# A change to a kernel

A Trainium2 kernel in raw Bass. Each change is traced through the code before it is run; then its result is given, and at the end why.

## The inputs

From the reference program:

~~~python
kernel_name = 'mk_gnn_resnorm_d2_gnn_r32_d7b6f4'
~~~

The reference program's inputs, by name, type and shape:

~~~text
x: float32 [3125, 64]
src: int32 [100000]
dst: int32 [100000]
edge_attr_16: float32 [100000, 16]
L0_gnn_W_att: float32 [64, 16]
L0_gnn_W_i: float32 [64, 64]
L0_gnn_b_i: float32 [64]
L0_gnn_W_j: float32 [64, 64]
L0_gnn_b_j: float32 [64]
L0_gnn_W_v: float32 [64, 64]
L0_gnn_b_v: float32 [64]
L0_gnn_res_dense_W: float32 [3, 64, 64]
L0_gnn_res_dense_b: float32 [3, 64]
L0_gnn_res_res_W: float32 [3, 64, 64]
L0_gnn_res_res_b: float32 [3, 64]
L0_gnn_gate: float32 [64]
L1_gnn_l1_wq: float32 [64, 128]
L1_gnn_l1_bq: float32 [128]
L1_gnn_l1_wk: float32 [64, 128]
L1_gnn_l1_bk: float32 [128]
L1_gnn_l1_wv: float32 [64, 128]
L1_gnn_l1_bv: float32 [128]
L1_gnn_l1_ws: float32 [64, 64]
L1_gnn_l1_bs: float32 [64]
L1_gnn_l2_wq: float32 [64, 128]
L1_gnn_l2_bq: float32 [128]
L1_gnn_l2_wk: float32 [64, 128]
L1_gnn_l2_bk: float32 [128]
L1_gnn_l2_wv: float32 [64, 128]
L1_gnn_l2_bv: float32 [128]
L1_gnn_l2_ws: float32 [64, 64]
L1_gnn_l2_bs: float32 [64]
~~~

## The kernel

This version passes the check below. Parts that the changes do not touch are left out, as marked.

~~~python
from contextlib import ExitStack
import concourse.bass as bass
from concourse import mybir
N = 3125
E = 100000
F = 64
R = 16
P = 125
NT = N // P
G = 8
# ... lines 11 to 19 stand in the diff
NC = 13
BLK = 2
MW = -(-N // (NC * BLK))
D = BLK * MW
ND = NC * D
QKN = 11
QC = ND // QKN
# ... lines 27 to 33 stand in the diff
LOG_LAG = 3
HI = 5
LO = N // HI
LOW = LO + 7
PIECES = 3
# ... lines 39 to 44 stand in the diff
EXP_LN_SET = 6
VW = F + 1
ATT = NC * NT
def build(nc, x, src, dst, edge_attr, W_att, W_i, b_i, W_j, b_j, W_v, b_v, rd_W, rd_b, rr_W, rr_b, gate,
          wq1, bq1, wk1, bk1, wv1, bv1, ws1, bs1, wq2, bq2, wk2, bk2, wv2, bv2, ws2, bs2, out):
    f32 = mybir.dt.float32
    f16 = mybir.dt.float16
    bf16 = mybir.dt.bfloat16
    i32 = mybir.dt.int32
    ALU = mybir.AluOpType
    ACT = mybir.ActivationFunctionType
    AX = mybir.AxisListType.X
    layers = [(wq1, bq1, wk1, bk1, wv1, bv1, ws1, bs1), (wq2, bq2, wk2, bk2, wv2, bv2, ws2, bs2)]
    xj_dram = nc.dram_tensor("xj_rows", [N, F], f32, kind="Internal").ap()
    cnt_dram = nc.dram_tensor("edge_counts", [128 * FILLS * FILL, 1], f32, kind="Internal").ap()
    cnt_fills = cnt_dram.rearrange("(p a b) o -> p a (b o)", p=128, a=FILLS)
    cnt_rows = cnt_dram[0:N * ND, :].rearrange("(t p d) o -> p t (d o)", p=P, t=NT)
    log_dram = nc.dram_tensor("log_counts", [NT, P, ND], f32, kind="Internal").ap()
    ctx = ExitStack()
    with ctx:
        ctx.enter_context(nc.allow_non_contiguous_dma(reason="short bias columns"))
        def sb(name, cols, dt=f32):
            return ctx.enter_context(nc.sbuf_tensor(name, [128, cols], dt))
        sems = {}
        def sem(name):
            if name not in sems:
                sems[name] = ctx.enter_context(nc.semaphore(name))
            return sems[name]
        T = sb("scores", 2 * NT * HEADS * D)
        Xt = sb("x_nodes", (NT + 1) * F)
        X1t = sb("x1_nodes", NT * F)
        Ht = sb("h_nodes", NT * F)
        SKt = sb("skip_nodes", NT * F)
        hTt = sb("h_features", ND)
        qTt = sb("q_features", ND)
        kTt = sb("k_features", ND)
        Vt = sb("v_nodes", NT * HEADS * VW)
        O1t = sb("attended1", ND)
        Rt = sb("running_max", HEADS * D)
        MBt = sb("max_of_targets", HEADS * D)
        CL = sb("counts_and_logs", 2 * RING * D)
        qct = sb("q_chunk", HEADS * D)
        WL = sb("layer_weights", 2 * (128 + 128 + 192))
# ... lines 88 to 94 stand in the diff
        PS = ctx.enter_context(nc.psum_tensor("PS", [128, 8, 512], f32))
        def grid(t, a, off=0, b=None, parts=128):
            return t[0:parts, off:off + a * b].rearrange("p (a b) -> p a b", b=b)
        X = Xt[0:P, :].rearrange("p (j h f) -> p j h f", h=2, f=F)
        X1 = grid(X1t, NT, 0, F, P)
        H = grid(Ht, NT, 0, F, P)
        SK = grid(SKt, NT, 0, F, P)
        BD = grid(SKt, 9, 0, 128)
        BDraw = grid(T, 9, 0, 128)
        xT2 = O1t[:, 0:HC]
        M = kTt[:, 0:HC]
        Z = qTt[:, 0:HC]
        LG = Vt[:, 0:HC]
        XA = hTt[:, 0:HC]
# ... lines 109 to 115 stand in the diff
        def taken(n):
            o = take(n)
# ... lines 118 to 139 stand in the diff
        src_i = taken(EJ).bitcast(i32)
# ... lines 141 to 147 stand in the diff
        assert at[0] <= 2 * NT * HEADS * D, at[0]
        srcf_all, dstf_all = cnt_all, trash_all
# ... lines 150 to 165 stand in the diff
        Tt = T[0:P, :].rearrange("p (b i h d) -> p b i h d", b=2, i=NT, h=HEADS)
        RM = Rt[0:P, :].rearrange("p (h d) -> p h d", h=HEADS)
        MB = MBt[0:P, :].rearrange("p (h d) -> p h d", h=HEADS)
        Cb = [CL[0:P, r * D:(r + 1) * D] for r in range(RING)]
        Lb = [CL[0:P, (RING + r) * D:(RING + r + 1) * D] for r in range(RING)]
        hT = hTt[:, :]
# ... lines 172 to 178 stand in the diff
        att4 = T[0:P, 5000:5000 + NT * HEADS * F].rearrange("p (t h c) -> p t h c", t=NT, h=HEADS)
        lnsum, lnvar = T[0:P, 9000:9000 + NT], T[0:P, 9100:9100 + NT]
        lnsq = grid(T, NT, 10000, F, P)
        def wq_(l):
            return WL[:, l * 448:l * 448 + 128]
        def wk_(l):
            return WL[:, l * 448 + 128:l * 448 + 256]
        def wv_(l):
            return WL[:, l * 448 + 256:l * 448 + 448]
        pairs = [PS[:, 0:3, 0:500], PS[:, 3:4, 0:P]]
        block_at = [PS[:, j // 4, (j % 4) * P:(j % 4 + 1) * P] for j in range(HALF)]
        node_at = [PS[0:P, j // 4, (j % 4) * 128:(j % 4 + 1) * 128] for j in range(HALF)]
        score_ring = [PS[0:P, r, 0:HEADS * D] for r in range(BANKS)]
        lin5 = PS[:, 0:5, 0:LC]
        def qk_bank(n):
            return PS[:, n % BANKS, 0:QC]
        def product(stage, a):
            return PS[:, (5 * stage + a) % 8, 0:LC]
        def cols(v, a):
            return v[:, a * LC:(a + 1) * LC]
# ... lines 199 to 209 stand in the diff
            for i, w in enumerate((W_i, W_j, W_v)):
                eng.dma_start(BDraw[q, i, q], w).then_inc(sem("weights_loaded"), 16)
            for i, w in ((3, rd_W), (6, rr_W)):
                eng.dma_start(BDraw[q, i:i + 3, q], w.rearrange("k g f -> g k f")).then_inc(sem("weights_loaded"), 16)
            for i, b in enumerate((b_i, b_j, b_v, gate)):
                eng.dma_start(BC[q, i:i + 1], b.rearrange("(f o) -> f o", o=1)).then_inc(sem("weights_loaded"), 16)
            for i, b in ((4, rd_b), (7, rr_b)):
                eng.dma_start(BC[q, i:i + 3], b.rearrange("k f -> f k")).then_inc(sem("weights_loaded"), 16)
        block = ctx.enter_context(nc.Block())
# ... lines 219 to 252 stand in the diff
                    for r in range(RING):
                        sp.wait_ge(sem(f"log_stored{r}"), 16 * ATT // RING)
                def settled():
                    sp.sem_inc(sem("sync_waited"), 1)
                def load(c, i):
                    n = l * ATT + c * NT + i
                    r = i % RING
                    if not (isinstance(n, int) and n < RING):
                        sp.wait_ge(sem("scored"), n - RING + 1)
                        settled()
                        if l == 0:
                            sp.wait_ge(sem(f"log_stored{r}"), 16 * (NT // RING) * c + 16 * (i // RING))
                        settled()
                    src_rows = log_dram.rearrange("t p d -> p t d") if l else cnt_rows
                    sp.dma_start(Cb[r], src_rows[:, i, bass.ds(c * D, D)]).then_inc(sem(f"count_loaded{r}"), 16)
                def store(c, i):
                    n = l * ATT + c * NT + i
                    sp.wait_ge(sem("masked"), n + 1)
                    settled()
                    sp.dma_start(log_dram[i, :, bass.ds(c * D, D)], Cb[i % RING]).then_inc(sem(f"log_stored{i % RING}"), 16)
                def chunk(c):
                    for i in range(NT + 3):
                        if i < NT:
                            load(c, i)
                        if l == 0 and i >= 3:
                            store(c, i - 3)
                chunk(0)
                with sp.Fori(1, NC) as c:
                    chunk(c)
            sp.wait_ge(sem("result_ready"), 1)
            sp.dma_start(out.rearrange("(t p) f -> p t f", p=P), H).then_inc(sem("stored"), 16)
            sp.wait_ge(sem("stored"), 16)
# ... lines 285 to 292 stand in the diff
                                    pattern=[[-1, 128]], channel_multiplier=1).then_inc(sem("ident_ready"), 1)
            nc.gpsimd.memset(WL[:, :], 0.0).then_inc(sem("weights_cleared"), 1)
# ... lines 295 to 305 stand in the diff
                pool.indirect_dma_start(gx[u][:, s * F:(s + 1) * F], None, xj_dram,
# ... lines 307 to 314 stand in the diff
            def group(g, u, scatters):
                pool.wait_ge(sem("targets_staged"), g + 1)
# ... lines 317 to 327 stand in the diff
            with pool.Fori(BEHIND // 2, NG // 2) as k:
                for u in range(2):
                    group(2 * k + u, u, True)
            pool.wait_ge(sem("indexed"), 2 * NG)
            for h in range(NG - BEHIND, NG):
                for s in range(G):
                    scatter(h, s, cidx_all[:, h * G:(h + 1) * G], cnt_all[:, h * G:(h + 1) * G])
            for l in range(2):
                if l:
                    pool.wait_ge(sem("att_block"), 9 * l)
                    nc.gpsimd.memset(hTt[F:F + 1, :], 1.0).then_inc(sem("hT_cleared"), 1)
                def shift(c, b, i):
# ... lines 340 to 342 left out
                with pool.Fori(0, NC // 2) as k:
# ... lines 344 to 349 left out
        def _(act):
# ... lines 351 to 375 left out
            ssp(xT2)
            act.wait_ge(sem("bd_in_psum"), 1)
            nc.scalar.activation(BD[:, 0:8, :].rearrange("p (a b) c -> p a (b c)", a=2), PS[:, 4:6, :], ACT.Copy).then_inc(sem("bd_ready"), 1)
            nc.scalar.activation(BD[:, 8, :], PS[:, 6, 0:128], ACT.Copy).then_inc(sem("bd_ready"), 1)
            act.wait_ge(sem("watt_in_psum"), 1)
            nc.scalar.activation(WattT, PS[0:R, 7, 0:F], ACT.Copy).then_inc(sem("wattT_copied"), 1)
            lin_bias(1)
            ssp(Z)
            act.wait_ge(sem("xj_in_psum"), 1)
            for h in range(2):
                nc.scalar.activation(XJn[:, HALF * h:HALF * h + 12, :].rearrange("p (a b) f -> p a b f", a=3),
                                     PS[0:P, 0:3, :].rearrange("p a (b h f) -> p a b h f", h=2, f=F)[:, :, :, h, :],
# ... lines 388 to 394 stand in the diff
                act.dma_start(Wblk[R * j:R * j + R, F * j:F * j + F], WattT).then_inc(sem("wblk_ready"), 16)
            lin_bias(0)
            ssp(Z)
            def copy_fT(g):
                act.wait_ge(sem("fT_in_psum"), g + 1)
                act.wait_ge(sem("g_in_psum"), g)
                nc.scalar.activation(fT, PS[:, 7, 0:EP], ACT.Copy).then_inc(sem("fT_copied"), 1)
            def edge_group(g, last):
                act.wait_ge(sem("messages"), g + 1)
                nc.scalar.activation(pieces[:, 0, :], msg, ACT.Copy).then_inc(sem("piece1"), 1)
                act.wait_ge(sem("left1"), g + 1)
                nc.scalar.activation(pieces[:, 1, :], left, ACT.Copy).then_inc(sem("piece2"), 1)
                if not last:
# ... lines 408 to 411 left out
            with act.Fori(1, NG // 2 - 1) as k:
                for u in range(2):
                    edge_group(2 * k + u, False)
            for u in range(2):
                edge_group(NG - 2 + u, u == 1)
# ... lines 417 to 430 left out
            for h in range(2):
                nc.scalar.activation(H[:, HALF * h:HALF * h + 12, :].rearrange("p (a b) f -> p a b f", a=3),
                                     PS[0:P, 0:3, :].rearrange("p a (b h f) -> p a b h f", h=2, f=F)[:, :, :, h, :],
                                     ACT.Copy).then_inc(sem("y_nodes"), 1)
            nc.scalar.activation(H[:, 12, :], PS[0:P, 3, 0:F], ACT.Copy).then_inc(sem("y_nodes"), 1)
# ... lines 436 to 442 left out
            for l in range(2):
                act.wait_ge(sem("hT_cleared"), 2 * (l + 1))
                for b in range(7):
                    n = min(4, NT - 4 * b)
                    act.wait_ge(sem("h_block"), 7 * l + b + 1)
                    nc.scalar.activation(hT[0:F, 4 * b * P:(4 * b + n) * P], PS[0:F, b, 0:n * P], ACT.Copy
# ... lines 449 to 452 left out
                def values(b):
                    n = min(2, NT - 2 * b)
                    act.wait_ge(sem("v_in_psum"), 13 * l + b + 1)
                    pv = PS[0:P, 6 + b % 2, 0:n * 192].rearrange("p (t c) -> p t c", t=n)
                    for h in range(HEADS):
                        nc.scalar.activation(V[:, 2 * b:2 * b + n, h, 0:F], pv[:, :, F * h:F * h + F], ACT.Copy).then_inc(sem("v_copied"), 1)
                    nc.scalar.activation(SK[:, 2 * b:2 * b + n, :], pv[:, :, 128:192], ACT.Copy).then_inc(sem("v_copied"), 1)
                def logs(c, i):
                    n = c * NT + i
                    act.wait_ge(sem(f"count_loaded{i % RING}"), 16 * (NT // RING) * c + 16 * (i // RING + 1))
                    if not (isinstance(n, int) and n < RING):
# ... lines 464 to 467 left out
                def exps(c, b, i):
                    if isinstance(c, int) and c == NC - 1:
# ... lines 470 to 476 left out
                def copy_q(c):
                    if not (isinstance(c, int) and l == 0 and c == 0):
                        act.wait_ge(sem("scores_in_psum"), l * ATT + c * NT)
                    for h in range(HEADS):
                        nc.scalar.activation(qc[F * h:F * h + F, h * D:h * D + D], qT[F * h:F * h + F, bass.ds(c * D, D)], ACT.Copy
                                             ).then_inc(sem("qc_ready"), 1)
                def stage(c, b, first, last):
                    if not last and l == 0:
                        for i in range(LOG_LAG):
                            logs(c, i)
                    if not first:
                        act.wait_ge(sem("max_in_psum"), l * NC + c)
                        nc.scalar.activation(MB, PS[0:P, 7, 0:HEADS * D].rearrange("p (h d) -> p h d", h=HEADS), ACT.Copy).then_inc(sem("max_spread"), 1)
                    for i in range(NT):
                        if not first:
                            exps(c - 1, 1 - b, i)
                        if not last and l == 0 and i + LOG_LAG < NT:
                            logs(c, i + LOG_LAG)
                        if first and i % 2 == 0:
                            values(i // 2)
                    if not last and not (isinstance(c, int) and c == NC - 1):
                        copy_q(c + 1)
                    if not first:
                        act.wait_ge(sem("weighted_sums"), l * ATT + c * NT)
                        for h in range(HEADS):
                            nc.scalar.activation(AO[h][:, bass.ds((c - 1) * D, D)], PS[0:VW, 6, h * D:(h + 1) * D], ACT.Copy
# ... lines 503 to 509 left out
                with act.Fori(0, NC // 2 - 1) as k:
# ... lines 511 to 515 left out
                for b in range(9):
                    n = min(3, NT - 3 * b)
                    act.wait_ge(sem("att_block"), 9 * l + b + 1)
                    nc.scalar.activation(NDn[:, 3 * b:3 * b + n].rearrange("p t h c -> p (t h c)"), PS[0:P, b % 6, 0:n * HEADS * VW], ACT.Copy
# ... lines 520 to 522 left out
        def _(dve):
            ssp_n, lin_n = [0], [0]
            def ssp(z, dest):
                ssp_n[0] += 1
                dve.wait_ge(sem("ssp_ln"), ssp_n[0])
                nc.vector.scalar_tensor_tensor(dest, z, 0.0, LG, ALU.max, ALU.add).then_inc(sem("ssp_done"), 1)
            chain = [0]
            def link(ins):
                chain[0] += 1
                ins.then_inc(sem("vector_chain"), 1)
                dve.wait_ge(sem("vector_chain"), chain[0])
            nc.vector.memset(qc, 0.0).then_inc(sem("qc_zeroed"), 1)
            nc.vector.memset(halfc[:, :], 0.5).then_inc(sem("half_set"), 1)
            nc.vector.memset(X[:, HALF - 1, 1, :], 0.0).then_inc(sem("pad_zeroed"), 1)
            dve.wait_ge(sem("ident_ready"), 1)
            nc.vector.tensor_copy(identh[:, :], ident[:, :]).then_inc(sem("ident16_ready"), 1)
            nc.vector.tensor_scalar(identk[:, :], ident[:, :], float(ND), None, ALU.mult).then_inc(sem("ident16_ready"), 1)
            for k in range(HI):
                nc.vector.memset(hi_k[:, k, :], float(k)).then_inc(sem("hi_numbers"), 1)
            dve.wait_ge(sem("trash_iota"), 1)
            link(nc.vector.tensor_copy(trash, trash_i))
            dve.wait_ge(sem("iota_set"), 1)
            nc.vector.tensor_copy(iota_h, iota_i).then_inc(sem("iota_ready"), 1)
            dve.wait_ge(sem("low_ready"), 1)
            nc.vector.tensor_copy(lowh, low).then_inc(sem("low16_ready"), 1)
            def prepare_edges():
                dve.wait_ge(sem("edges_loaded"), 64)
                nc.vector.tensor_scalar(srch_all, src_i, float(-KC), None, ALU.add).then_inc(sem("edges_ready"), 1)
                nc.vector.tensor_scalar(dsth_all, dst_i, float(-KC), None, ALU.add).then_inc(sem("edges_ready"), 1)
                nc.vector.tensor_copy(dstf_all, dst_i).then_inc(sem("vector_chain"), 1)
                chain[0] += 1
                link(nc.vector.tensor_copy(srcf_all, src_i))
                nc.vector.scalar_tensor_tensor(key_all, srcf_all, float(ND), dstf_all, ALU.mult, ALU.add).then_inc(sem("vector_chain"), 1)
                chain[0] += 1
                link(nc.vector.tensor_scalar(hi_all, srcf_all, float(LO), None, ALU.is_ge))
# ... lines 558 to 564 stand in the diff
                nc.vector.tensor_copy(dcur[u], dst_i[:, bass.ds(g * G, G)]).then_inc(sem("targets_staged"), 1)
            def stage_counts(h, u, first):
                if not first:
                    dve.wait_ge(sem("count_added"), 16 * G * (h - 1))
                nc.vector.tensor_copy(cidx[u], cidx_all[:, bass.ds(h * G, G)]).then_inc(sem("counts_staged"), 1)
                nc.vector.tensor_copy(cnt[u], cnt_all[:, bass.ds(h * G, G)]).then_inc(sem("counts_staged"), 1)
            def stage_keys(g):
# ... lines 572 to 592 stand in the diff
                if not first:
                    dve.wait_ge(sem("tile_summed"), G * (g - 1) + s + 1)
                nc.vector.tensor_scalar(onehot[:, s, :], iota_h, los[:, s:s + 1], None, ALU.is_equal).then_inc(sem("low_matched"), 1)
            def compute(g, u, k, first, counts, last):
                sl = bass.ds(g * G, G)
                nc.vector.tensor_copy(los, lo_all[:, sl]).then_inc(sem("rows_staged"), 1)
                nc.vector.tensor_tensor(hi_is, hi_all[:, sl].unsqueeze(1).to_broadcast([EP, HI, G]), hi_k, ALU.is_equal
                                        ).then_inc(sem("rows_staged"), 1)
                dve.wait_ge(sem(f"gathered{u}"), 16 * G * (k + 1))
                dve.wait_ge(sem("g_in_psum"), g + 1)
                nc.vector.tensor_tensor(msg, gx[u], PS[:, 6, :], ALU.mult).then_inc(sem("messages"), 1)
                if not last:
                    stage_targets(g + 2, u)
                dve.wait_ge(sem("rows_staged"), 2 * g + 2)
                for s in range(4):
                    match_low(g, s, first)
                dve.wait_ge(sem("messages"), g + 1)
                dve.wait_ge(sem("piece1"), g + 1)
                nc.vector.tensor_tensor(left, msg, pieces[:, 0, :], ALU.subtract).then_inc(sem("left1"), 1)
                for s in range(4, G):
                    match_low(g, s, first)
                dve.wait_ge(sem("left1"), g + 1)
                dve.wait_ge(sem("piece2"), g + 1)
                nc.vector.tensor_tensor(pieces[:, 2, :], left, pieces[:, 1, :], ALU.subtract).then_inc(sem("piece3"), 1)
                dve.wait_ge(sem("piece3"), g + 1)
                for s in range(G):
                    for k in range(HI):
                        nc.vector.tensor_scalar(spread[:, s, :, k, :], pieces[:, :, s * F:(s + 1) * F], hi_is[:, k, s:s + 1], None, ALU.mult
                                                ).then_inc(sem("tile_spread"), 1)
                if counts is not None:
                    stage_counts(g + 2 - BEHIND, u, counts)
# ... lines 624 to 634 left out
            def edge_group(g, u, k, first=False, counts=None, last=False, end=False):
                if not end:
                    stage_keys(g + 1)
                compute(g, u, k, first, counts, last)
                if not end:
                    dedupe(g + 1)
            for g in range(BEHIND):
                edge_group(g, g % 2, g // 2, g == 0, None if g < BEHIND - 2 else g == BEHIND - 2)
            with dve.Fori(BEHIND // 2, NG // 2 - 1) as k:
                for u in range(2):
                    edge_group(2 * k + u, u, k, counts=False)
            for u in range(2):
                edge_group(NG - 2 + u, u, NG // 2 - 1, last=True, end=u == 1)
            dve.wait_ge(sem("tile_summed"), G * NG)
            nc.vector.memset(AGG[:, HALF - 1, 1, :], 0.0).then_inc(sem("pad_zeroed"), 1)
            copies = 0
            for b in range(HI):
                for h in range(2):
                    his = [k for k in range(HI) if (HI * k + b >= HALF) == h]
                    j = HI * his[0] + b - HALF * h
# ... lines 655 to 661 left out
            nc.vector.tensor_tensor(M[:, 0:1500].rearrange("p (a b) -> p a b", a=3), M[:, 0:1500].rearrange("p (a b) -> p a b", a=3),
                                    pairs[0], ALU.add).then_inc(sem("m_part"), 1)
            nc.vector.tensor_tensor(M[:, 1500:HC], M[:, 1500:HC], PS[:, 3, 0:P], ALU.add).then_inc(sem("m_part"), 1)
            dve.wait_ge(sem("m_part"), 2)
            dve.sem_inc(sem("m_updated"), 1)
            for k in range(3):
                for a in range(5):
                    dve.wait_ge(sem("product_done"), 10 * k + a + 1)
                    nc.vector.tensor_scalar(cols(Z, a), product(2 * k, a), BC[:, 4 + k:5 + k], None, ALU.add
                                            ).then_inc(sem("block_biased"), 1)
                for a in range(5):
                    dve.wait_ge(sem("block_ln"), 5 * k + a + 1)
                    nc.vector.scalar_tensor_tensor(cols(XA, a), cols(Z, a), 0.0, cols(LG, a), ALU.max, ALU.add).then_inc(sem("block_ssp"), 1)
                for a in range(5):
                    dve.wait_ge(sem("product_done"), 10 * k + 5 + a + 1)
                    nc.vector.scalar_tensor_tensor(cols(M, a), product(2 * k + 1, a), BC[:, 7 + k:8 + k], cols(M, a), ALU.add, ALU.add
                                                   ).then_inc(sem("residual_added"), 1)
            for a in range(5):
                dve.wait_ge(sem("block_ln"), 15 + a + 1)
                nc.vector.scalar_tensor_tensor(cols(XA, a), cols(M, a), 0.0, cols(LG, a), ALU.max, ALU.add).then_inc(sem("block_ssp"), 1)
            for a in range(5):
                dve.wait_ge(sem("product_done"), 30 + a + 1)
                nc.vector.scalar_tensor_tensor(cols(Z, a), cols(xT2, a), BC[:, 3:4], product(6, a), ALU.mult, ALU.add
                                               ).then_inc(sem("gated"), 1)
            for a in range(5):
                dve.wait_ge(sem("gated"), a + 1)
                nc.vector.scalar_tensor_tensor(cols(Z, a), cols(Z, a), BC[:, 2:3], cols(xT2, a), ALU.add, ALU.add
                                               ).then_inc(sem("y_ready"), 1)
            def layernorm(k, dest):
                link(nc.vector.tensor_reduce(lnsum, H, AX, ALU.add))
                link(nc.vector.tensor_scalar(lnsum, lnsum, 1.0 / F, None, ALU.mult))
                nc.vector.tensor_tensor(H, H, lnsum.unsqueeze(2).to_broadcast([P, NT, F]), ALU.subtract).then_inc(sem("ln_centered"), 1)
                dve.wait_ge(sem("ln_squared"), k + 1)
                link(nc.vector.tensor_reduce(lnvar, lnsq, AX, ALU.add))
                nc.vector.tensor_scalar(lnvar, lnvar, 1.0 / F, 1e-5, ALU.mult, ALU.add).then_inc(sem("ln_var"), 1)
                dve.wait_ge(sem("ln_std"), k + 1)
                link(nc.vector.reciprocal(lnvar, lnvar))
                return nc.vector.tensor_tensor(dest, H, lnvar.unsqueeze(2).to_broadcast([P, NT, F]), ALU.mult)
            dve.wait_ge(sem("y_nodes"), 3)
            layernorm(0, X1).then_inc(sem("h_ready"), 1)
            for l in range(2):
                if l == 0:
                    dve.wait_ge(sem("y_ready"), 5)
                    link(nc.vector.memset(hTt[F:128, :], 0.0))
                    nc.vector.memset(hTt[F:F + 1, :], 1.0).then_inc(sem("hT_cleared"), 1)
                nc.vector.memset(hTt[0:F, N:ND], 0.0).then_inc(sem("hT_cleared"), 1)
                if l == 0:
                    for h in range(HEADS):
# ... lines 710 to 713 left out
                def log_mask(c, i):
                    dve.wait_ge(sem("logged"), c * NT + i + 1)
                    nc.vector.scalar_tensor_tensor(Cb[i % RING], Cb[i % RING], BIG, Lb[i % RING], ALU.mult, ALU.min
                                                   ).then_inc(sem("masked"), 1)
                def score(c, b, i):
# ... lines 719 to 724 left out
                    nc.vector.tensor_tensor(Tt[:, b, i], score_ring[i % BANKS].rearrange("p (h d) -> p h d", h=HEADS),
                                            Cb[i % RING].unsqueeze(1).to_broadcast([P, HEADS, D]), ALU.add).then_inc(sem("scored"), 1)
# ... lines 727 to 734 left out
                def column_max(c):
                    dve.wait_ge(sem("max_moved"), l * NC + c + 1)
                    nc.vector.tensor_reduce(mrow, PS[0:MW, 7, 0:BLK * HEADS * P].rearrange("p (a b) -> p a b", b=P), AX, ALU.max
                                            ).then_inc(sem("max_reduced"), 1)
                    dve.wait_ge(sem("max_reduced"), l * NC + c + 1)
                    nc.vector.tensor_scalar(mrow, mrow, FLOOR, None, ALU.max).then_inc(sem("max_ready"), 1)
                def stage_att(c, b, first):
                    for i in range(NT + 2):
                        if i < NT and l == 0:
                            log_mask(c, i)
                        if i == 0 and not first:
# ... lines 746 to 750 left out
                with dve.Fori(0, NC // 2) as k:
# ... lines 752 to 758 left out
                link(nc.vector.tensor_scalar(rec, NDn[:, :, :, F], 1e-16, None, ALU.add))
                link(nc.vector.reciprocal(rec, rec))
                link(nc.vector.tensor_tensor(att, NDn.rearrange("p t h c -> p (t h) c")[:, :, 0:F],
                                             rec.rearrange("p t h -> p (t h)").unsqueeze(2).to_broadcast([P, NT * HEADS, F]), ALU.mult))
                link(nc.vector.tensor_tensor(H, att4[:, :, 0, :], att4[:, :, 1, :], ALU.add))
                ins = nc.vector.scalar_tensor_tensor(H, H, 0.5, SK, ALU.mult, ALU.add)
                if l == 0:
                    link(ins)
                    dve.sem_inc(sem("h_ready"), 1)
                else:
                    link(ins)
            link(nc.vector.tensor_tensor(H, H, X1, ALU.add))
            layernorm(1, H).then_inc(sem("result_ready"), 1)
        @block.tensor
        def _(pe):
            lin_n = [0]
            def lin(w, v):
                pe.wait_ge(sem("lin_used"), lin_n[0])
                lin_n[0] += 1
                for a in range(5):
# ... lines 779 to 785 stand in the diff
                    ins = nc.tensor.transpose(block_at[j], a[:, j, :, :].rearrange("p h f -> p (h f)"), ident[0:P, 0:P])
                ins.then_inc(sem(name), 1)
            def to_nodes(a, name):
                for j in range(HALF):
                    ins = nc.tensor.transpose(node_at[j], a[:, j * P:(j + 1) * P], ident[:, :])
                ins.then_inc(sem(name), 1)
            to_features(X, "x_blocks")
            pe.wait_ge(sem("weights_loaded"), 16 * 22)
            for i in range(9):
                ins = nc.tensor.transpose(PS[:, 4 + i // 4, (i % 4) * 128:(i % 4 + 1) * 128], BDraw[:, i, :], ident[:, :])
            ins.then_inc(sem("bd_in_psum"), 1)
            pe.wait_ge(sem("watt_loaded"), 16)
            nc.tensor.transpose(PS[0:R, 7, 0:F], Watt, ident[0:F, 0:F]).then_inc(sem("watt_in_psum"), 1)
            pe.wait_ge(sem("bd_ready"), 2)
            pe.wait_ge(sem("ssp_done"), 1)
            lin(1, XA)
            pe.wait_ge(sem("ssp_done"), 2)
            to_nodes(XJ, "xj_in_psum")
            pe.wait_ge(sem("xj_part"), 4)
            lin(0, XA)
            pe.wait_ge(sem("lin_used"), 2)
            pe.wait_ge(sem("ident16_ready"), 2)
# ... lines 808 to 814 stand in the diff
                    ins = nc.tensor.matmul(PS[:, 5, o:o + EP], dsth[:, s:s + 1].to_broadcast([EP, EP]), identh[:, :], start=False, stop=True)
                ins.then_inc(sem("keys_in_psum"), 1)
            def turn_features(g, u, k):
                pe.wait_ge(sem(f"f_loaded{u}"), 32 * (k + 1))
                pe.wait_ge(sem("fT_copied"), g)
                nc.tensor.transpose(PS[:, 7, 0:EP], f8[u], ident[:, :]).then_inc(sem("fT_in_psum"), 1)
            def filters(g):
                pe.wait_ge(sem("fT_copied"), g + 1)
                pe.wait_ge(sem("messages"), g)
                nc.tensor.matmul(PS[:, 6, :], fT, Wblk, start=True, stop=True).then_inc(sem("g_in_psum"), 1)
            def sum_tile(g, s, first):
                pe.wait_ge(sem("low_matched"), G * g + s + 1)
                pe.wait_ge(sem("tile_spread"), HI * (G * g + s + 1))
                for b in range(HI):
                    for i in range(PIECES):
                        ins = nc.tensor.matmul(PS[:, b, 0:HI * F], onehot[:, s, b * P:b * P + 128], spread[:, s, i].rearrange("p h f -> p (h f)"),
                                               start=first and s == 0 and i == 0, stop=False, skip_group_check=True)
                ins.then_inc(sem("tile_summed"), 1)
            def edge_group(g, u, k, first, last):
                for s in range(G):
                    sum_tile(g, s, first)
                    if last:
# ... lines 837 to 850 left out
            with pe.Fori(1, NG // 2 - 1) as k:
                for u in range(2):
                    edge_group(2 * k + u, u, k, False, False)
            for u in range(2):
                edge_group(NG - 2 + u, u, NG // 2 - 1, False, u == 1)
# ... lines 856 to 872 left out
            for l in range(2):
                Hin = X1 if l == 0 else H
                pe.wait_ge(sem("h_ready"), l + 1)
                for b in range(7):
                    n = min(4, NT - 4 * b)
                    for t in range(n):
                        ins = nc.tensor.transpose(PS[0:F, b, t * P:(t + 1) * P], Hin[:, 4 * b + t, :], ident[0:P, 0:P])
# ... lines 880 to 889 left out
                def values(b):
# ... lines 891 to 893 left out
                    for t in range(2 * b, min(2 * b + 2, NT)):
                        ins = nc.tensor.matmul(PS[0:P, 6 + b % 2, t % 2 * 192:(t % 2 + 1) * 192], hT[:, t * P:(t + 1) * P], wv_(l),
                                               start=True, stop=True)
                    ins.then_inc(sem("v_in_psum"), 1)
                def scores(c, i):
                    n = l * ATT + c * NT + i
                    if not (isinstance(n, int) and n < BANKS):
# ... lines 901 to 903 left out
                def weighted(c, b, i):
# ... lines 905 to 908 left out
                    for h in range(HEADS):
                        ins = nc.tensor.matmul(PS[0:VW, 6, h * D:(h + 1) * D], V[:, i, h, :], Tt[:, b, i, h, :],
                                               start=i == 0 and h == 0, stop=i == NT - 1, skip_group_check=True)
                    ins.then_inc(sem("weighted_sums"), 1)
                def move_max(c):
                    pe.wait_ge(sem("max_run"), l * ATT + (c + 1) * NT)
                    for q in range(BLK * HEADS):
                        ins = nc.tensor.transpose(PS[0:MW, 7, q * P:(q + 1) * P], Rt[0:P, q * MW:(q + 1) * MW], ident[0:P, 0:P])
                    ins.then_inc(sem("max_moved"), 1)
                def spread_max(c):
                    pe.wait_ge(sem("max_ready"), l * NC + c + 1)
                    for q in range(BLK * HEADS):
                        ins = nc.tensor.matmul(PS[0:P, 7, q * MW:(q + 1) * MW], mrow[:, q:q + 1].to_broadcast([MW, P]),
                                               ident[0:MW, 0:MW], start=True, stop=True)
                    ins.then_inc(sem("max_in_psum"), 1)
                def stage_att(c, b, first, last):
                    if not last:
                        pe.wait_ge(sem("qc_ready"), HEADS * (l * NC + c + 1))
                    for i in range(LAG):
                        if not last:
                            scores(c, i)
                        if not first and i == 0:
                            move_max(c - 1)
                        if not first and i == 1:
                            spread_max(c - 1)
                    for i in range(NT):
                        if not last and i + LAG < NT:
                            scores(c, i + LAG)
                        if first and i % 2 == 0:
                            values(i // 2)
                        if not first:
                            weighted(c - 1, 1 - b, i)
# ... lines 941 to 943 left out
                with pe.Fori(0, NC // 2) as k:
# ... lines 945 to 948 left out
                for b in range(9):
# ... lines 950 to 952 left out
                    for t in range(3 * b, 3 * b + n):
                        for h in range(HEADS):
                            o = (2 * (t - 3 * b) + h) * VW
                            ins = nc.tensor.transpose(PS[0:P, b % 6, o:o + VW], AO[h][:, t * P:(t + 1) * P], ident[0:VW, 0:VW])
# ... lines 957 to 976 left out
~~~

## The check

Each version is built for the chip and then run in the instruction-level simulator with its race detector on. The run must end, and the outputs must be finite and agree with the reference within bounds. A version can fail by a data race, a semaphore race, a deadlock, NaN or inf, wrong values, a read of memory that it has not written, or a refusal by the build. The simulator fills memory that was never written with NaN and refuses most reads of bytes that still belong to an earlier tile.

## Change 1, to the kernel above

~~~diff
--- before.py
+++ after.py
@@ -11,9 +11,10 @@
 EP = 128
 EJ = -(-E // (EP * 2 * G)) * 2 * G
 NG = EJ // G
-LASTP = E - (EP - 1) * EJ
-LASTG = LASTP // G
-assert 0 < LASTP and LASTP % (2 * G) == 0 and 2 * LASTG >= NG
+SHORT = E // EP
+LONGS = E - EP * SHORT
+TAILG = SHORT // G
+assert SHORT + 1 <= EJ and TAILG == NG - 1 and LONGS % 16 == 0
 HALF = (NT + 1) // 2
 HC = HALF * P
 LC = HC // 5
@@ -27,7 +28,7 @@
 assert MW <= P and 2 * D <= 512 and QC * QKN == ND and QC <= 512
 FILLS = 50
 EARLY_FILLS = 8
-FILL = -(-(N * ND + EP) // (128 * FILLS))
+FILL = -(-(N * ND + 2 * EP) // (128 * FILLS))
 RING = 5
 BANKS = 6
 LAG = 5
@@ -39,6 +40,8 @@
 BEHIND = 8
 KC = N // 2
 KEY0 = KC * (ND + 1)
+EARLIER = 4 * EP
+SPLIT = P // 16 * 16
 BIG = 1e30
 FLOOR = -1e20
 HEADS = 2
@@ -88,7 +91,7 @@
         BC = sb("bias_columns", 12)
         ident = sb("identity", 128)
         identh = sb("identity16", 128, f16)
-        small = sb("small", 192)
+        small = sb("small", 224)
         halfc = sb("half_column", 1)
         kh = sb("keys16", 2 * G, f16)
         identk = sb("identity_scaled16", 128, f16)
@@ -109,7 +112,7 @@
         XJ = T[:, 1200:1200 + HC]
         XJn = grid(T, NT + 1, 3000, F, P)
         cfill = CL[:, 0:FILL]
-        at = [4700]
+        at = [5000]
         def take(n):
             at[0] += n
             return at[0] - n
@@ -118,22 +121,20 @@
             return T[:, o:o + n]
         def taken16(n, dt):
             return taken((n + 1) // 2).bitcast(dt)
-        gx = [taken(G * F), taken(G * F)]
+        gx = [X1t[:, u * G * F:(u + 1) * G * F] for u in range(2)]
         f8 = [taken(G * R), taken(G * R)]
         fT = taken(EP)
         Wblk = taken(G * F)
-        low = taken(EP)
-        lowh = taken16(EP, bf16)
+        low = taken(3 * EP)
+        lowh = taken16(3 * EP, bf16)
+        ranked = taken16(G * 2 * EP, bf16).rearrange("p (s c) -> p s c", s=G)
         o = take(R)
         Watt = T[0:F, o:o + R]
         o = take(F)
         WattT = T[0:R, o:o + F]
         iota_i = taken(LOW).bitcast(i32)
         iota_h = taken16(LOW, f16)
-        SelP = taken16(G * EP, bf16).rearrange("p (a b) -> p a b", b=EP)
-        SelW = taken16(G * EP, bf16).rearrange("p (a b) -> p a b", b=EP)
-        msg = taken(G * F)
-        left = taken(G * F)
+        msg, left = (Ht[:, u * G * F:(u + 1) * G * F] for u in range(2))
         pieces = taken16(PIECES * G * F, bf16).rearrange("p (i c) -> p i c", i=PIECES)
         onehot = taken16(G * LOW, bf16).rearrange("p (s c) -> p s c", s=G)
         spread = taken16(G * PIECES * HI * F, bf16).rearrange("p (s i h f) -> p s i h f", s=G, i=PIECES, h=HI)
@@ -141,7 +142,7 @@
         dst_o = take(EJ)
         dst_i = T[:, dst_o:dst_o + EJ].bitcast(i32)
         hi_all, lo_all, key_all, trash_all = (taken(EJ) for _ in range(4))
-        assert at[0] >= 11600
+        at[0] = max(at[0], 11600)
         cnt_all = taken(EJ)
         cidx_all = taken(EJ).bitcast(i32)
         srch_all, dsth_all = taken16(EJ, f16), taken16(EJ, f16)
@@ -150,16 +151,16 @@
         sc = [0]
         def col(n):
             sc[0] += n
-            assert sc[0] <= 160
+            assert sc[0] <= 192
             return small[:, sc[0] - n:sc[0]]
-        moved, weight, los = (col(G) for _ in range(3))
+        moved, weight, los, keyc = (col(G) for _ in range(4))
         hi_is = col(HI * G).rearrange("p (k s) -> p k s", k=HI)
         hi_k = col(HI * G).rearrange("p (k s) -> p k s", k=HI)
         dcur = [col(G).bitcast(i32) for _ in range(2)]
         cidx = [col(G).bitcast(i32) for _ in range(2)]
         cnt = [col(G) for _ in range(2)]
-        trash_i = col(1).bitcast(i32)
-        trash = col(1)
+        trash_i = col(2).bitcast(i32)
+        trash = col(2)
         srch, dsth = kh[:, 0:G], kh[:, G:2 * G]
         sums = [PS[0:P, b, 0:HI * F].rearrange("p (h f) -> p h f", h=HI) for b in range(HI)]
         AGG = X
@@ -172,7 +173,7 @@
         qT, kT, qc = qTt[:, :], kTt[:, :], qct[:, :]
         V = Vt[0:P, :].rearrange("p (t h c) -> p t h c", t=NT, h=HEADS)
         AO = [hTt[0:VW, :], O1t[0:VW, :]]
-        mrow = small[0:MW, 160:160 + BLK * HEADS]
+        mrow = small[0:MW, 192:192 + BLK * HEADS]
         NDn = T[0:P, 0:NT * HEADS * VW].rearrange("p (t h c) -> p t h c", t=NT, h=HEADS)
         rec = T[0:P, 4000:4000 + NT * HEADS].rearrange("p (t h) -> p t h", t=NT)
         att = grid(T, NT * HEADS, 5000, F, P)
@@ -199,11 +200,15 @@
         def five(v):
             return v.rearrange("p (a b) -> p a b", a=5)
         def edge_parts(a):
-            return [(slice(0, EP - 1), a[0:(EP - 1) * EJ]), (slice(EP - 1, EP), a[(EP - 1) * EJ:E])]
-        def load_features(eng, g, u, last):
-            for (q, rows), first in zip(edge_parts(edge_attr), (g, g - LASTG if last else g)):
+            cut = LONGS * (SHORT + 1)
+            return [(slice(0, LONGS), SHORT + 1, a[0:cut]), (slice(LONGS, EP), SHORT, a[cut:E])]
+        def load_features(eng, g, u):
+            for q, width, rows in edge_parts(edge_attr):
                 v = rows.rearrange("(p j) r -> p (j r)", p=q.stop - q.start)
-                eng.dma_start(f8[u][q, :], v[:, bass.ds(first * (G * R), G * R)]).then_inc(sem(f"f_loaded{u}"), 16)
+                n = G * R
+                if isinstance(g, int) and g == TAILG:
+                    n = (width - g * G) * R
+                eng.dma_start(f8[u][q, 0:n], v[:, bass.ds(g * (G * R), n)]).then_inc(sem(f"f_loaded{u}"), 16)
         def load_weights(eng, h):
             eng.wait_ge(sem("bd_zeroed"), 1)
             q = slice(64 * h, 64 * h + 64)
@@ -219,34 +224,36 @@
         @block.sync
         def _(sp):
             xv = x.rearrange("(t p) f -> p t f", p=P)
-            sp.dma_start(X[:, :, 0, :], xv[:, 0:HALF, :]).then_inc(sem("x_loaded"), 16)
-            sp.dma_start(X[:, 0:NT - HALF, 1, :], xv[:, HALF:NT, :]).then_inc(sem("x_loaded"), 16)
+            for q in (slice(0, SPLIT), slice(SPLIT, P)):
+                sp.dma_start(X[q, :, 0, :], xv[q, 0:HALF, :]).then_inc(sem("x_loaded"), 16)
+                sp.dma_start(X[q, 0:NT - HALF, 1, :], xv[q, HALF:NT, :]).then_inc(sem("x_loaded"), 16)
             load_weights(sp, 0)
             sp.wait_ge(sem("edges_padded"), 2)
             for a, dest in ((src, src_i), (dst, dst_i)):
-                for q, keys in edge_parts(a):
-                    sp.dma_start(dest[q, 0:EJ if q.start == 0 else LASTP], keys.rearrange("(p j) -> p j", p=q.stop - q.start)
+                for q, width, keys in edge_parts(a):
+                    sp.dma_start(dest[q, 0:width], keys.rearrange("(p j) -> p j", p=q.stop - q.start)
                                  ).then_inc(sem("edges_loaded"), 16)
             sp.dma_start(Watt, W_att).then_inc(sem("watt_loaded"), 16)
             for u in range(2):
-                load_features(sp, u, u, False)
+                load_features(sp, u, u)
             sp.wait_ge(sem("fills_set"), 1)
             for a in range(FILLS):
                 if a == EARLY_FILLS:
-                    sp.wait_ge(sem("xj_stored"), 16)
+                    sp.wait_ge(sem("xj_stored"), 32)
                 sp.dma_start(cnt_fills[:, a, :], cfill).then_inc(sem("counts_cleared"), 16)
             sp.wait_ge(sem("weights_cleared"), 1)
             for l, (wq, bq, wk, bk, wv, bv, ws, bs) in enumerate(layers):
                 for w, b, dest in ((wq, bq, wq_(l)), (wk, bk, wk_(l)), (wv, bv, wv_(l)[:, 0:128]), (ws, bs, wv_(l)[:, 128:192])):
                     sp.dma_start(dest[0:F, :], w).then_inc(sem("layer_weights"), 16)
                     sp.dma_start(dest[F:F + 1, :], b.rearrange("(o f) -> o f", o=1)).then_inc(sem("layer_weights"), 16)
-            def load_f(g, u, last):
+            def load_f(g, u):
                 sp.wait_ge(sem("fT_in_psum"), g - 1)
-                load_features(sp, g, u, last)
-            for first, end, last in ((1, LASTG // 2, False), (LASTG // 2, NG // 2, True)):
-                with sp.Fori(first, end) as k:
-                    for u in range(2):
-                        load_f(2 * k + u, u, last)
+                load_features(sp, g, u)
+            with sp.Fori(1, NG // 2 - 1) as k:
+                for u in range(2):
+                    load_f(2 * k + u, u)
+            for u in range(2):
+                load_f(NG - 2 + u, u)
             sp.wait_ge(sem("count_added"), 16 * EJ)
             for l in range(2):
                 if l:
@@ -285,8 +292,8 @@
         @block.gpsimd
         def _(pool):
             nc.gpsimd.memset(BDraw, 0.0).then_inc(sem("bd_zeroed"), 1)
-            nc.gpsimd.iota(src_i[:, LASTP:EJ], pattern=[[0, EJ - LASTP]], base=N, channel_multiplier=0).then_inc(sem("edges_padded"), 1)
-            nc.gpsimd.memset(T[:, dst_o + LASTP:dst_o + EJ], 0.0).then_inc(sem("edges_padded"), 1)
+            nc.gpsimd.iota(src_i[:, SHORT:EJ], pattern=[[0, EJ - SHORT]], base=N, channel_multiplier=0).then_inc(sem("edges_padded"), 1)
+            nc.gpsimd.memset(T[:, dst_o + SHORT:dst_o + EJ], 0.0).then_inc(sem("edges_padded"), 1)
             nc.gpsimd.memset(ident[:, :], 0.0).then_inc(sem("ident_zeroed"), 1)
             pool.wait_ge(sem("ident_zeroed"), 1)
             nc.gpsimd.affine_select(out=ident[:, :], in_=ident[:, :], compare_op=ALU.not_equal, fill=1.0, base=0,
@@ -295,11 +302,11 @@
             nc.gpsimd.memset(Wblk, 0.0).then_inc(sem("wblk_zeroed"), 1)
             nc.gpsimd.memset(cfill, -0.5).then_inc(sem("fills_set"), 1)
             nc.gpsimd.iota(iota_i, pattern=[[1, LOW]], base=0, channel_multiplier=0).then_inc(sem("iota_set"), 1)
-            nc.gpsimd.memset(low, float(2 * EP)).then_inc(sem("low_set"), 1)
+            nc.gpsimd.memset(low, float(EARLIER)).then_inc(sem("low_set"), 1)
             pool.wait_ge(sem("low_set"), 1)
-            nc.gpsimd.affine_select(out=low, in_=low, compare_op=ALU.is_gt, fill=1.0, base=0,
-                                    pattern=[[-1, EP]], channel_multiplier=1).then_inc(sem("low_ready"), 1)
-            nc.gpsimd.iota(trash_i, pattern=[[0, 1]], base=N * ND, channel_multiplier=1).then_inc(sem("trash_iota"), 1)
+            nc.gpsimd.affine_select(out=low, in_=low, compare_op=ALU.is_gt, fill=1.0, base=EP,
+                                    pattern=[[-1, 3 * EP]], channel_multiplier=1).then_inc(sem("low_ready"), 1)
+            nc.gpsimd.iota(trash_i, pattern=[[EP, 2]], base=N * ND, channel_multiplier=1).then_inc(sem("trash_iota"), 1)
             def settled():
                 pool.sem_inc(sem("pool_waited"), 1)
             def gather(g, u, s):
@@ -307,8 +314,9 @@
                                         bass.IndirectOffsetOnAxis(ap=dcur[u][:, s:s + 1], axis=0)
                                         ).then_inc(sem(f"gathered{u}"), 16)
             def scatter(h, s, index, value):
-                pool.wait_ge(sem("count_added"), 16 * G * h + 16 * s)
-                settled()
+                if s % 2 == 0:
+                    pool.wait_ge(sem("count_added"), 16 * G * h + 16 * s)
+                    settled()
                 pool.indirect_dma_start(cnt_dram, bass.IndirectOffsetOnAxis(ap=index[:, s:s + 1], axis=0),
                                         value[:, s:s + 1], None, compute_op=ALU.add
                                         ).then_inc(sem("count_added"), 16)
@@ -317,11 +325,13 @@
                 if scatters:
                     pool.wait_ge(sem("counts_staged"), 2 * (g - BEHIND) + 2)
                 settled()
-                for s in range(G):
-                    gather(g, u, s)
+                for s in range(0, G, 2):
                     if scatters:
-                        scatter(g - BEHIND, s, cidx[u], cnt[u])
-            pool.wait_ge(sem("xj_stored"), 16)
+                        for e in range(2):
+                            scatter(g - BEHIND, s + e, cidx[u], cnt[u])
+                    for e in range(2):
+                        gather(g, u, s + e)
+            pool.wait_ge(sem("xj_stored"), 32)
             for g in range(BEHIND):
                 group(g, g % 2, False)
             pool.wait_ge(sem("counts_cleared"), 16 * FILLS)
@@ -388,7 +398,8 @@
                                      ACT.Copy).then_inc(sem("xj_part"), 1)
                 nc.scalar.activation(XJn[:, HALF * h + 12, :], PS[0:P, 3, F * h:F * h + F], ACT.Copy).then_inc(sem("xj_part"), 1)
             act.wait_ge(sem("xj_part"), 4)
-            act.dma_start(xj_dram.rearrange("(t p) f -> p t f", p=P), XJn[:, 0:NT, :]).then_inc(sem("xj_stored"), 16)
+            for q in (slice(0, SPLIT), slice(SPLIT, P)):
+                act.dma_start(xj_dram.rearrange("(t p) f -> p t f", p=P)[q], XJn[q, 0:NT, :]).then_inc(sem("xj_stored"), 16)
             act.wait_ge(sem("wblk_zeroed"), 1)
             act.wait_ge(sem("wattT_copied"), 1)
             for j in range(G):
@@ -558,7 +569,8 @@
                 for k in range(2, HI + 1):
                     link(nc.vector.scalar_tensor_tensor(hi_all, srcf_all, float(k * LO), hi_all, ALU.is_ge, ALU.add))
                 nc.vector.scalar_tensor_tensor(lo_all, hi_all, float(-LO), srcf_all, ALU.mult, ALU.add).then_inc(sem("edges_ready"), 1)
-                link(nc.vector.tensor_scalar(trash_all, key_all, -1.0, trash, ALU.mult, ALU.add))
+                for e in range(2):
+                    link(nc.vector.tensor_scalar(trash_all[:, e:EJ:2], key_all[:, e:EJ:2], -1.0, trash[:, e:e + 1], ALU.mult, ALU.add))
                 nc.vector.tensor_scalar(key_all, key_all, float(-KEY0), None, ALU.add).then_inc(sem("edges_ready"), 1)
                 dve.wait_ge(sem("edges_ready"), 4)
             def stage_targets(g, u):
@@ -572,21 +584,20 @@
                 dve.wait_ge(sem("keys_in_psum"), 2 * g)
                 nc.vector.tensor_copy(srch, srch_all[:, bass.ds(g * G, G)]).then_inc(sem("keys_staged"), 1)
                 nc.vector.tensor_copy(dsth, dsth_all[:, bass.ds(g * G, G)]).then_inc(sem("keys_staged"), 1)
+                nc.vector.tensor_copy(keyc, key_all[:, bass.ds(g * G, G)]).then_inc(sem("key_columns"), 1)
             def dedupe(g):
                 sl = bass.ds(g * G, G)
-                for b in range(2):
-                    q = slice(4 * b, 4 * b + 4)
-                    dve.wait_ge(sem("keys_in_psum"), 2 * g + b + 1)
-                    nc.vector.tensor_tensor(SelP[:, q, :], PS[:, 5, 0:4 * EP].rearrange("p (a b) -> p a b", a=4),
-                                            key_all[:, bass.ds(g * G + 4 * b, 4)].unsqueeze(2).to_broadcast([EP, 4, EP]), ALU.is_equal
-                                            ).then_inc(sem("matched"), 1)
-                dve.wait_ge(sem("matched"), 2 * g + 2)
-                nc.vector.tensor_tensor(SelW, SelP, lowh.unsqueeze(1).to_broadcast([EP, G, EP]), ALU.mult).then_inc(sem("ranked"), 1)
-                dve.wait_ge(sem("ranked"), g + 1)
-                nc.vector.tensor_reduce(weight, SelW, AX, ALU.add).then_inc(sem("weighted"), 1)
-                dve.wait_ge(sem("weighted"), g + 1)
+                dve.wait_ge(sem("key_columns"), g + 1)
+                for s in range(G):
+                    if s % 4 == 0:
+                        dve.wait_ge(sem("keys_in_psum"), 2 * g + s // 4 + 1)
+                    pair, e = s // 2 % 2, s % 2
+                    nc.vector.scalar_tensor_tensor(ranked[:, s, :], PS[:, 5, 2 * EP * pair:2 * EP * pair + 2 * EP], keyc[:, s:s + 1],
+                                                   lowh[:, EP * (1 - e):EP * (3 - e)], ALU.is_equal, ALU.mult, accum_out=weight[:, s:s + 1]
+                                                   ).then_inc(sem("matched"), 1)
+                dve.wait_ge(sem("matched"), G * (g + 1))
                 nc.vector.tensor_copy(cnt_all[:, sl], weight).then_inc(sem("indexed"), 1)
-                nc.vector.scalar_tensor_tensor(moved, weight, float(2 * EP), trash_all[:, sl], ALU.is_ge, ALU.mult).then_inc(sem("moved"), 1)
+                nc.vector.scalar_tensor_tensor(moved, weight, float(EARLIER), trash_all[:, sl], ALU.is_ge, ALU.mult).then_inc(sem("moved"), 1)
                 dve.wait_ge(sem("moved"), g + 1)
                 nc.vector.scalar_tensor_tensor(cidx_all[:, sl], key_all[:, sl], float(KEY0), moved, ALU.add, ALU.add).then_inc(sem("indexed"), 1)
             def match_low(g, s, first):
@@ -779,7 +790,7 @@
                     ins = nc.tensor.matmul(PS[:, a, 0:LC], BD[:, w, :], v[:, a * LC:(a + 1) * LC], start=True, stop=True)
                 ins.then_inc(sem("lin_done"), 1)
             pe.wait_ge(sem("ident_ready"), 1)
-            pe.wait_ge(sem("x_loaded"), 32)
+            pe.wait_ge(sem("x_loaded"), 64)
             pe.wait_ge(sem("pad_zeroed"), 1)
             def to_features(a, name):
                 for j in range(HALF):
@@ -808,7 +819,7 @@
             pe.wait_ge(sem("wattT_copied"), 1)
             def match_keys(g, b):
                 pe.wait_ge(sem("keys_staged"), 2 * g + 2)
-                pe.wait_ge(sem("matched"), 2 * g + b)
+                pe.wait_ge(sem("matched"), G * g + 4 * b)
                 for s in range(4 * b, 4 * b + 4):
                     o = (s - 4 * b) * EP
                     nc.tensor.matmul(PS[:, 5, o:o + EP], srch[:, s:s + 1].to_broadcast([EP, EP]), identk[:, :], start=True, stop=False)
~~~

### Trace

1. The hunks in order.
 - Constants: LASTP and LASTG go; SHORT, LONGS and TAILG come; FILL has 2*EP; EARLIER and SPLIT are new.
 - `small` grows 192 to 224 columns; `mrow` moves to column 192; `keyc`, two-column `trash_i` and `trash` are added.
 - T layout: start 5000; `gx` moves to X1t, `msg` and `left` to Ht; `low`/`lowh` are 3*EP wide; `ranked` replaces SelP and SelW.
 - `edge_parts`, `load_features`: rows of 782 and 781 edges, short tail load.
 - sync: x in four DMAs, `xj_stored` 32, peeled tail of the feature loop.
 - gpsimd: pads from SHORT, wider affine_select, two-column trash iota, scatters in unordered pairs.
 - scalar: two xj stores. vector: trash by parity, `keyc`, `dedupe` with `accum_out`. tensor: `x_loaded` 64, `matched` counted by G.

2. Constants. EJ = 49*16 = 784 and NG = 98. SHORT = 781, LONGS = 100000 - 99968 = 32, TAILG = 97 = NG - 1; 782 <= 784 and 32 % 16 = 0, so the assert holds. MW = 121, D = 242, ND = 3146, N*ND = 9831250. FILL = ceil(9831506/6400) = 1537, as before; the table has 9836800 cells, so trash indices to 9831505 fit.

3. Space in T: 5000; f8 5256; fT 5384; Wblk 5896; low 6280; lowh 6472; ranked (1024) 7496; Watt and WattT 7576; iota_i (632) 8208; iota_h 8524; pieces 9292; onehot 11820; spread 15660; src_i and dst_i 17228; four tables 20364; cnt 21148; cidx 21932; two fp16 halves 22716. The limit is 24200. `small`: 32 + 80 + 48 + 2 + 2 = 164 <= 192, and mrow ends at 196. The named tensors total about 207068 bytes per partition with 128 bytes of growth; the limit is about 208 KiB. It fits.

4. Do the aliases in X1t and Ht meet a live owner? 2*512 = 1024 columns fit 1600. X1 is first written by `layernorm(0, X1)`, on the engine that read gx after `gathered{u}`; the gathers write nothing later. H is first written by the scalar engine at `y_nodes`, far downstream of the last `piece3` and `tile_summed`. `cnt_all` and `cidx_all`, which late scatters read, start at 20364, clear of lnsq at 10000..11600. No overlap in time.

5. Edge split. cut = 25024 = 32*782, and the rest 74976 = 96*781. The pads occupy columns 781..783, the DMAs write 0:782 or 0:781 after `edges_padded` >= 2, so column 781 of partitions 0..31 is overwritten in order and every cell is written. Four DMAs give 64, which `edges_loaded` waits for.

6. Features. Trip k = 1 loads groups 2 and 3 after `fT_in_psum` >= 1 and 2, so the transposes of groups 0 and 1 have read f8. k = 47 loads 94 and 95; the peeled part loads 96 and 97. Group 97 has an int g, n = 6*16 = 96 or 5*16 = 80, ending at 12416 + 96 = 12512 = 782*16 and 12496 = 781*16. Each u gets 49*32, the last wait. Does the unwritten tail of f8[1] matter? It holds group 95, finite. Pad edges have src 3125, hi 5, which matches none of hi_k 0..4, so `spread` is 0 there.

7. The x and xj splits. SPLIT = 112; partitions 0..111 and 112..124 cover 125. Four DMAs give 64, the wait on the tensor engine; two stores give 32, the wait on sync and on gpsimd. All printed consumers ask for the full count.

8. The rank mask. `affine_select` keeps 512 where 128 + p - c > 0. For e = 0 the slice starts at 128, so column j has 512 where j < p; for e = 1 it starts at 0, 512 where j < 128 + p. That is "earlier in the pair of 256". A first edge weighs at most 256 < 512, and any later one at least 512. 1 and 512 are exact in bf16.

9. `dedupe` on bank 5. For s = 2, pair 1, e 0, columns 256..511, which match_keys filled with s = 2 and 3; s = 5 reads 0..255 after the second `keys_in_psum`. For g = 0 the tensor engine's b = 1 waits `matched` >= 4, after s = 0..3 have read; g = 1, b = 0 waits 8; g = 97, b = 1 waits 780. No PE write meets a read. `keyc` is written after `edges_ready` and read after `key_columns` >= g+1; its next write follows the wait `matched` >= G*(g+1). `weight` is read after the same wait. `lowh` is copied before the chained `link` operations on the same engine.

10. Operands: one PSUM input, one SBUF tensor and one fp32 [128,1] scalar; the Trainium skill allows the Vector engine at most one tensor input from PSUM, and this instruction has one. The accumulator output is fp32 in SBUF. The Trainium skill does not say which operation this form accumulates with; a sum is what the code needs, and that stays a residual risk.

11. Trash. `trash_all[:, e:EJ:2]` takes trash column e; G is even, so column parity equals s % 2. A moved edge gets N*ND + p + 128e, unique in the pair. `dstf_all` shares trash_all, but its reader key_all finished under `link`, and key_all is shifted only afterwards; `edges_ready` still reaches 4.

12. Can the two unordered scatters of a pair hit one cell? Real keys: only the first of 256 keeps the cell. Pads have key N*ND, equal to the trash cell of p = 0, e = 0. Pair 780/781: the first pad is p = 32, e = 1; it takes N*ND, while column 780's p = 0 is first in order and is never moved. Pair 782/783: p = 0, e = 0 is the first and keeps N*ND; the others get distinct cells. So the addresses are disjoint. The Trainium skill warns that an accumulating DMA loses a write to the same bytes that lands in between; no bytes are shared inside a pair. The next even s waits 16*G*h + 16*s, which only both earlier completions can make.

13. Semaphore count and cycles. With at most two scatters in flight, 16*G*(h-1) in stage_counts needs groups 0..h-2 wholly done, since the next pair is held until then; cidx[u] is safe. The gathers now come after a pair of scatters: group 8 scatters group 0, staged by compute(6), which needs the gathers of group 6, already issued. No cycle. The final total is 16*784.

14. Weighing. The riskiest new access is the odd scatter without a wait, closed by the pairwise mask and `pattern=[[EP, 2]]`, provided the detector judges actual addresses. The second risk is the meaning of `accum_out`. No traced line fails, so the forecast is a pass.

Verdict before the run: it passes the check (chance of passing: 80 in 100).

### Result

The version passed the check. It also gave the right result on a Trainium2 chip.

## Why change 1 passed

A near version failed with a data race:

~~~text
RaceCondition: Single-core race (core 0)
WRITE(scores) without proper synchronization with prior op WRITE(scores) which is DVE instruction #36, but this WRITE is only synchronized with DVE instructions through #34.
[cut]
~~~

From that version to this one:

~~~diff
--- before.py
+++ after.py
@@ -113,5 +113,5 @@
         XJn = grid(T, NT + 1, 3000, F, P)
         cfill = CL[:, 0:FILL]
-        at = [4700]
+        at = [5000]
         def take(n):
             at[0] += n
@@ -122,5 +122,5 @@
         def taken16(n, dt):
             return taken((n + 1) // 2).bitcast(dt)
-        gx = [taken(G * F), taken(G * F)]
+        gx = [X1t[:, u * G * F:(u + 1) * G * F] for u in range(2)]
         f8 = [taken(G * R), taken(G * R)]
         fT = taken(EP)
@@ -128,5 +128,5 @@
         low = taken(3 * EP)
         lowh = taken16(3 * EP, bf16)
-        ranked = taken16(2 * EP, bf16)
+        ranked = taken16(G * 2 * EP, bf16).rearrange("p (s c) -> p s c", s=G)
         o = take(R)
         Watt = T[0:F, o:o + R]
@@ -135,6 +135,5 @@
         iota_i = taken(LOW).bitcast(i32)
         iota_h = taken16(LOW, f16)
-        msg = taken(G * F)
-        left = taken(G * F)
+        msg, left = (Ht[:, u * G * F:(u + 1) * G * F] for u in range(2))
         pieces = taken16(PIECES * G * F, bf16).rearrange("p (i c) -> p i c", i=PIECES)
         onehot = taken16(G * LOW, bf16).rearrange("p (s c) -> p s c", s=G)
@@ -144,5 +143,5 @@
         dst_i = T[:, dst_o:dst_o + EJ].bitcast(i32)
         hi_all, lo_all, key_all, trash_all = (taken(EJ) for _ in range(4))
-        assert at[0] >= 11600
+        at[0] = max(at[0], 11600)
         cnt_all = taken(EJ)
         cidx_all = taken(EJ).bitcast(i32)
@@ -594,5 +593,5 @@
                         dve.wait_ge(sem("keys_in_psum"), 2 * g + s // 4 + 1)
                     pair, e = s // 2 % 2, s % 2
-                    nc.vector.scalar_tensor_tensor(ranked, PS[:, 5, 2 * EP * pair:2 * EP * pair + 2 * EP], keyc[:, s:s + 1],
+                    nc.vector.scalar_tensor_tensor(ranked[:, s, :], PS[:, 5, 2 * EP * pair:2 * EP * pair + 2 * EP], keyc[:, s:s + 1],
                                                    lowh[:, EP * (1 - e):EP * (3 - e)], ALU.is_equal, ALU.mult, accum_out=weight[:, s:s + 1]
                                                    ).then_inc(sem("matched"), 1)
~~~

The easiest place to break is the scratch output of the new `scalar_tensor_tensor`. Each group issues eight of them on the Vector engine, and within a half (s = 0..3 or 4..7) no wait on an earlier one stands between them; the waits `keys_in_psum` at s = 0 and 4 concern the tensor engine. Only the sums in `weight` are wanted, yet every instruction also writes its full output.

The near version wrote all eight into one 256-element slot, `ranked = taken16(2 * EP, bf16)`, inside `scores`. The checker's message shows the rule on the Vector engine: a later write to the same bytes must be synchronized with the prior one, even on the same engine. It names a write to `scores` against DVE #36, synchronized only through #34; likely two neighbouring trips of the s loop.

Here `ranked = taken16(G * 2 * EP, bf16)` with `ranked[:, s, :]` gives each s its own 256 elements. Reuse by the next group is closed by `dve.wait_ge(sem("matched"), G * (g + 1))`. The accumulator columns `weight[:, s:s + 1]` are distinct too. The slots grow from 128 to 1024 fp32 columns; moving `gx`, `msg` and `left` to X1t and Ht frees 2048.

The trace in hindsight. The forecast was right, but the trace never tested the write that broke the near version. Step 9 covers bank 5, `keyc`, `weight` and `lowh`; step 3 counts `ranked` only as space. No step asks whether consecutive writes of `ranked` overlap. Step 14 therefore ranks "the odd scatter without a wait" as riskiest, while the run shows a closer hazard, closed by the eight slots.

Recounted, 207068 bytes, 22716 of 24200 columns, FILL 1537, 12512 and 12496, wait 780, and 16*784 all hold.

The pass settles the doubts left open in step 10 (the accumulator sums as needed, also right on the chip) and step 14 (the detector accepts the paired scatters). Step 4's order before `y_nodes` leans partly on left-out lines.

To carry over. When a fused Vector instruction with `accum_out` replaces separate ones in a loop, check its full-size output as well as the accumulator: without a wait or an explicit drain between trips, each trip needs its own slot, and slot reuse needs a wait on completion or an explicit drain.
